# A change to a kernel

A Trainium2 kernel in raw Bass. Each change is traced through the code before it is run; then its result is given, and at the end why.

## The inputs

From the reference program:

~~~python
kernel_name = 'mk_decoder_preln_d2_seqx_r8_05be36'
~~~

The reference program's inputs, by name, type and shape:

~~~text
x: float32 [16, 64, 256]
ctx_1024: float32 [16, 64, 128]
mask_BxS2_bf1: bool [16, 64]
L0_attn_W_in: float32 [1280, 256]
L0_attn_W_dt: float32 [512, 128]
L0_attn_b_dt: float32 [512]
L0_attn_conv_w: float32 [512, 1, 4]
L0_attn_conv_b: float32 [512]
L0_attn_A_log: float32 [512, 16]
L0_attn_D_param: float32 [512]
L0_attn_W_out: float32 [256, 512]
L0_xattn_Wq: float32 [256, 2048]
L0_xattn_Wk: float32 [128, 2048]
L0_xattn_Wv: float32 [128, 2048]
L0_xattn_Wo: float32 [2048, 256]
L0_xattn_gq: float32 [128]
L0_xattn_gk: float32 [128]
L0_ffn_w_router: float32 [2, 256]
L0_ffn_w_fc: float32 [2, 1024, 256]
L0_ffn_w_proj: float32 [2, 256, 1024]
L1_attn_Wqkv: float32 [768, 256]
L1_attn_b_qkv: float32 [768]
L1_attn_Wout: float32 [256, 256]
L1_attn_b_out: float32 [256]
L1_xattn_Wq: float32 [256, 2048]
L1_xattn_Wk: float32 [128, 1024]
L1_xattn_Wv: float32 [128, 1024]
L1_xattn_Wo: float32 [2048, 256]
L1_ffn_w_gate: float32 [1024, 256]
L1_ffn_w_up: float32 [1024, 256]
L1_ffn_w_down: float32 [256, 1024]
~~~

## The kernel

This version passes the check below. Parts that the changes do not touch are left out, as marked.

~~~python
from contextlib import ExitStack
import concourse.bass as bass
from concourse import mybir
F32 = mybir.dt.float32
BF16 = mybir.dt.bfloat16
U8 = mybir.dt.uint8
ALU = mybir.AluOpType
ACT = mybir.ActivationFunctionType
AX = mybir.AxisListType
B, S, D = 16, 64, 256
TOK = B * S
NT = TOK // 128
KH = D // 128
HALF = TOK // 2
EPS = 1e-5
DI, DXB, DST, DCONV, DTR = 512, 64, 16, 4, 128
NK = DI // 128
CD, HD, NH = 128, 128, 16
NKV = 8
HID = 1024
HB = HID // 128
HDS = D // NH
M_X, M_B, M_C, M_DT = DI, DI + 2 * 128, DI + 2 * 128 + DXB, 2 * DI + 2 * 128 + DXB
M_COLS = M_DT + DTR
MAGIC = 1.5 * 2.0 ** 23
NEG = -1e30
QSCALE = float(HD) ** -0.5
LOG1P_SPLIT = 2.0 ** -8
SHARED = (3, 8, 14)
class Counted:
    def __init__(self, sem):
        self.sem, self.n = sem, 0
    def on(self, ins):
        ins.then_inc(self.sem, 1)
        self.n += 1
        return ins
def work_turns(order):
    seen, turns = {"act": 0, "dve": 0}, {}
    for w, (job, by) in enumerate(order):
        seen[by] += 1
        turns[job] = (w, by, seen[by])
    return turns
def program(nc, io, out):
    ctx = ExitStack()
    with ctx:
        def sb(name, shape, dt=F32):
            return ctx.enter_context(nc.sbuf_tensor(name, shape, dt))
        sems = {}
        def sem(name):
            if name not in sems:
                sems[name] = ctx.enter_context(nc.semaphore(name))
            return sems[name]
        ident = sb("ident", [128, 128])
        identb = sb("identb", [128, 128], BF16)
        ones = sb("ones", [128, 128])
        sel_b = sb("sel_b", [96, 32, 128], BF16)
        x = sb("x", [128, NT, D])
        xn = sb("xn", [128, NT, D])
        xnT = sb("xnT", [128, KH, TOK])
        ctxT = sb("ctxT", [128, TOK])
        ctxn = sb("ctxn", [128, NT, CD])
        stats = sb("stats", [128, NT, 6])
        mv = sb("mv", [128, NT, 2])
        rstd = sb("rstd", [128, NT])
        small = sb("small", [128, 160])
        parity = sb("parity", [128, 2])
        qb_half = sb("qb_half", [128, 2, 2])
        a_log = sb("a_log", [128, NK, DST])
        mpar = sb("mpar", [128, NK, 8])
        qkb = sb("qkb", [128, 4])
        ps = ctx.enter_context(nc.psum_tensor("ps", [128, 8, 512], F32))
        region = {"A": sb("region_a", [128, 48 * 256]), "B": sb("region_b", [128, 48 * 256]),
                  "C": sb("region_c", [128, 64 * 256]), "D": sb("region_d", [128, 4 * 256])}
        m_brows = nc.dram_tensor("m_brows", (NK * DST, TOK), F32).ap()
        m_rows = [nc.dram_tensor(f"m_rows{k}", (128, TOK), F32).ap() for k in range(NK)]
        def view(name, kb, shape, dt=F32, rows=128):
            size = 4 if dt == F32 else 2 if dt == BF16 else 1
            n = 1
            for d in shape:
                n *= d
            a = int(kb * 256)
            words = n * size // 4
            v = region[name][0:rows, a:a + words]
            if dt != F32:
                v = v.bitcast(dt)
            if len(shape) == 2:
                v = v.rearrange("p (a b) -> p a b", b=shape[1])
            if len(shape) == 3:
                v = v.rearrange("p (a b c) -> p a b c", b=shape[1], c=shape[2])
            return v
        eps_col = small[:, 0:1]
        one_col = small[:, 1:2]
        half_col, thr_col = small[:, 6:7], small[:, 7:8]
        gq_col, gk_col, g_col = small[:, 3:4], small[:, 4:5], small[:, 5:6]
        head_rows = small[:, 44:48]
        m_win = view("B", 0, [KH, M_COLS])
        m_wdt = view("B", 14, [DI])
        m_wout = view("B", 16, [NK, D])
        m_sb = view("B", 20, [2, TOK], BF16, 96)
        m_rowsT = view("B", 24, [TOK])
        m_cb = [view("B", 32, [TOK]), view("B", 36, [TOK]), view("C", 12, [TOK])]
        m_part = [view("B", 40 + 2 * i, [TOK], BF16) for i in range(3)]
        m_rest, m_dtl, m_e, m_ln, m_pos, m_acc = [view("A", 4 * i, [TOK]) for i in range(6)]
        m_below, m_sq, m_poly = m_rest, view("B", 40, [TOK]), view("B", 44, [TOK])
        m_wconv = view("B", 12, [NK, 128])
        m_xs = view("D", 0, [B, S])
        m_da = [view(r, kb, [B, S]) for r, kb in (("C", 0), ("C", 4), ("A", 24))]
        m_h = [view("C", kb, [TOK]) for kb in (8, 16, 20)]
        m_hc = [view(r, kb, [TOK]) for r, kb in (("C", 24), ("C", 28), ("B", 28))]
        m_u = view("C", 32, [NK, TOK])
        m_delta = [view("C", 48 + 4 * i, [B, S]) for i in range(2)]
        m_du = view("C", 56, [TOK])
        m_braw = view("A", 28, [TOK])
        m_bb = [xn[:, 4 * i:4 * i + 4, :].rearrange("p t n -> p (t n)") for i in range(2)]
        m_zs = view("C", 60, [TOK])
        wq = view("A", 0, [KH, NH * HD])
        wk = view("A", 16, [NH * HD])
        wvT = view("A", 24, [NH, CD])
        wo = view("A", 32, [NH, D])
        wqT1 = view("A", 0, [NH, D])
        wkT1 = view("A", 16, [NKV, CD])
        wvT1 = view("A", 20, [NKV, CD])
        wo1 = view("A", 24, [NH, D])
        wvo = view("C", 0, [NH, D])
        k_sq = view("C", 16, [4, HALF])
        q_sq = view("C", 24, [4, HALF])
        k_T = view("C", 32, [4, HALF])
        k_rn = [view("D", 0, [4, S * 4]), view("B", 32, [4, S * 4])]
        q_rows = view("B", 41, [HALF])
        wqk = view("C", 16, [NH, KH, CD])
        mask_add = view("C", 32, [B // 2, S])
        mask_f = view("C", 36, [B // 2, S])
        q_T = view("C", 40, [4, HALF])
        sm_t = view("C", 48, [B, S])
        sm_e = view("C", 52, [B, S])
        mask_u8 = view("C", 60, [B, S], U8)
        o_T = view("C", 56, [4, HALF])
        p_T = view("B", 44, [4, 256])
        f_fc = view("B", 0, [KH, 2 * HID])
        f_proj = view("B", 16, [2 * HB, D])
        f_neg = [view("C", 32 + 2 * i, [HALF]) for i in range(2)]
        f_leaky = [view("C", 36 + 2 * i, [HALF]) for i in range(2)]
        f_act = [view("C", 40 + 2 * i, [HALF]) for i in range(4)]
        f_router = view("B", 40, [KH, 2])
        a_wqkv = view("B", 32, [KH, 3 * D])
        a_wout = view("B", 38, [KH, D])
        a_bias = view("A", 40, [NH, S])
        a_bv = view("A", 44, [D])
        a_bo = view("A", 45, [D])
        a_qh = [view("C", 8 * i, [KH, TOK]) for i in range(2)]
        a_k = view("C", 16, [KH, TOK])
        a_v = view("C", 24, [NT, D])
        a_t = [view("C", 32 + 4 * i, [4, 4, S]) for i in range(2)]
        a_e = [view("C", 40 + 4 * i, [4, 4, S]) for i in range(2)]
        a_pT = [view("C", 48 + 4 * i, [4, 2, 128]) for i in range(2)]
        a_top = view("C", 56, [4, 4])
        a_den = view("C", 57, [NT, NH])
        a_o = view("B", 24, [NT, D])
        a_oT = view("D", 0, [KH, HALF])
        def a_heads(i):
            return slice(4 * (i % 4), 4 * (i % 4) + 4)
        def ln_bank(ln, g):
            return tiles2(2 + g % 2 if ln == 3 else g)
        t_w = [view("B", 8 * i, [2048]) for i in range(3)]
        t_wq = [view("B", kb, [2048], BF16) for kb in (24, 28, 40)]
        t_gate_q = t_wq[0].rearrange("p (k n) -> p k n", k=KH)
        t_up_q = t_wq[1].rearrange("p (k n) -> p k n", k=KH)
        t_down_q = t_wq[2].rearrange("p (k n) -> p k n", k=HB)
        t_xr = view("C", 16, [NT, D])
        t_xq = view("C", 24, [NT, D], BF16)
        t_xqT = view("C", 28, [KH, TOK], BF16)
        t_h = [view("C", 32 + 4 * i, [HID]) for i in range(2)]
        t_gate = [view("C", 40 + 4 * i, [HID]) for i in range(2)]
        t_hq = [view("C", 48 + 2 * i, [HID], BF16) for i in range(2)]
        t_r = [view("C", 56 + 4 * i, [HID]) for i in range(2)]
        t_hqT = [view("C", 2 * i, [HB, 128], BF16) for i in range(2)]
        magic_col, unmagic_col = small[:, 40:41], small[:, 41:42]
        def tiles2(a):
            return ps[:, a, :].rearrange("p (t n) -> p t n", t=2)
        def pair(a):
            return ps[:, a:a + 2, :].rearrange("p a n -> p (a n)")
        def shared(u):
            return u % DST in SHARED
        def shared_no(u):
            return len(SHARED) * (u // DST) + SHARED.index(u % DST)
        def own_products(u):
            return sum(not shared(v) for v in range(u + 1))
        def inputs(u):
            return pair(2 * (u % 2))
        PROJ_ORDER = [("low rank", 0), ("B", 0), ("dt", 0), ("x", 0), ("C", 0), ("conv", 0)]
        for k in range(NK):
            if k < NK - 1:
                PROJ_ORDER += [("dt", k + 1), ("C", k + 1)] + [("x", 1)] * (k == 1) + [("conv", k + 1)]
            PROJ_ORDER += [("z", k)]
        def proj_no(what, k):
            return PROJ_ORDER.index((what, k)) + 1
        PROJ_PAIR = {"x": 4, "C": 6, "dt": 0, "conv": 4}
        def proj_pair(what, k):
            return PROJ_PAIR[what] if k == 0 and what != "z" else 6
        def paired(layer, it):
            return int(layer == 0 and it < 7)
        def head_order(layer):
            order = []
            if layer == 1:
                order += [(("wvo", i, 0), "act") for i in range(NH // 2)]
                order += [(("wqk", i, 0), "act") for i in range(NH // 2)]
            for it in range(8 + 1):
                if it < 8:
                    for a in range(4):
                        order += [(("q", it, a), "act")]
                        if layer == 0:
                            order += [(("k", it, a), "act")]
                            if it < 2:
                                order += [(("wvo", 4 * it + a, 0), "act")]
                    if layer == 0:
                        order += [(("ss", it, 0), "act"), (("ss", it, 1), "act"), (("qr", it, 0), "act")]
                if it >= 1:
                    order += [(("pT", it - 1, c), "dve") for c in range(2)]
                if it < 8 and layer == 0:
                    order += [(("qn", it, 0), "act")]
                if it >= 1:
                    order += [(("o", it - 1, n), "act") for n in range(2 * paired(layer, it - 1), 4)]
            return order
        TURNS = [work_turns(head_order(0)), work_turns(head_order(1))]
        block = ctx.enter_context(nc.Block())
        @block.sync
        def _(sp):
            def load(dst, src, name):
                sp.dma_start(dst, src).then_inc(sem(name), 16)
            for g in range(4):
                load(x[:, 2 * g:2 * g + 2, :], io["x"][:, 2 * g:2 * g + 2, :], f"ld_rows{g}")
            load(ident[:, :], io["ident"], "ld_ident")
            for k in range(KH):
                load(m_win[:, k, :], io["m_win"][:, k, :], "ld_win")
            load(m_wdt, io["m_wdt"], "ld_m")
            load(mpar[:, :, :], io["mpar"], "ld_par")
            load(a_log[:, :, :], io["a_log"], "ld_par")
            load(m_wconv, io["m_wconv"], "ld_m")
            load(sel_b[:, :, :], io["sel_b"], "ld_m")
            for dst, name in ((ones, "ones"), (identb, "identb"), (parity, "parity")):
                load(dst[:], io[name], "ld_const")
            load(small[:, 3:5], io["g"], "ld_const")
            load(qkb[:, :], io["a_bqk"], "ld_const")
            load(m_wout, io["m_wout"], "ld_wout")
            load(wo, io["x0_wo"], "ld_x0")
            load(ctxT[:, :], io["ctxT"], "ld_x0")
            load(ctxn[:, :, :], io["ctxn"], "ld_x0")
            def store_rows(k):
                sp.wait_ge(sem("m_cT"), k + 1)
                sp.dma_start(m_rows[k], m_rowsT).then_inc(sem("st_rows"), 16)
            sp.wait_ge(sem("m_parts"), 1)
            for part in range(3):
                for a in range(2):
                    load(m_sb[32 * part:32 * part + 32, a, :], m_part[part][32 * a:32 * a + 32, :], "ld_sb")
            sp.wait_ge(sem("m_braw"), 1)
            sp.dma_start(m_brows, m_braw[0:64]).then_inc(sem("st_brows"), 16)
            store_rows(0)
            for u in range(NK * DST):
                k, n = u // DST, u % DST
                if n == 0:
                    sp.wait_ge(sem("st_rows"), 16 * (k + 1))
                if n == DST - 3 and k < NK - 1:
                    store_rows(k + 1)
                if u >= 3:
                    sp.wait_ge(sem("m_hc"), u - 2)
                if u + 2 < NK * DST and shared(u + 2):
                    j = shared_no(u + 2)
                    if j == 0:
                        sp.wait_ge(sem("st_brows"), 16)
                    if j >= 2:
                        sp.wait_ge(sem("m_put"), j - 1)
                    load(m_bb[j % 2], m_brows[u + 2:u + 3].partition_broadcast(128), f"ld_bb{j % 2}")
                load(m_cb[u % 3], m_rows[k][8 * n:8 * n + 8].partition_broadcast(DST), f"ld_cb{u % 3}")
                if k == NK - 1 and n >= 2 and n < DST - 2:
                    if n == 2:
                        sp.wait_ge(sem("m_delta"), NK)
                        sp.wait_ge(sem("m_u"), NK)
                    piece = slice(HALF * (n % 4), HALF * (n % 4) + HALF)
                    if n < 6:
                        load(wk[:, piece], io["x0_wk"][:, piece], "ld_xqk")
                    else:
                        load(wq[:, n // 4 % 2, piece], io["x0_wq"][:, n // 4 % 2, piece], "ld_xqk")
            sp.wait_ge(sem("m_scan"), NK * DST - 1)
            sp.wait_ge(sem("st_brows"), 16)
            load(wvT, io["x0_wvT"], "ld_x0")
            sp.wait_ge(sem("ln_xn"), 2 * NT)
            for name, dst in (("f_router", f_router), ("f_fc", f_fc), ("f_proj", f_proj)):
                load(dst, io[name], "ld_f")
            sp.wait_ge(sem("ln_xn"), 3 * NT)
            load(a_wqkv, io["a_wqkv"], "ld_a")
            load(a_wout, io["a_wout"], "ld_a")
            load(mask_u8, io["mask"].partition_broadcast(128), "ld_x1m")
            load(a_bias, io["a_bias"], "ld_a")
            load(a_bv, io["a_bv"].partition_broadcast(128), "ld_a")
            load(a_bo, io["a_bo"].partition_broadcast(128), "ld_a")
            for name, dst in (("x1_wvT", wvT1), ("x1_wo", wo1), ("x1_wqT", wqT1), ("x1_wkT", wkT1)):
                load(dst, io[name], "ld_x1")
            sp.wait_ge(sem("f_h"), 4 * HB)
            for i, name in enumerate(("t_gate", "t_up")):
                load(t_w[i], io[name], "ld_t")
            sp.wait_ge(sem("f_pr"), 4 * HB)
            load(t_w[2], io["t_down"], "ld_t")
            for t in range(NT):
                sp.wait_ge(sem("y_done"), t + 1)
                sp.dma_start(out[:, t, :], x[:, t, :]).then_inc(sem("st_out"), 16)
            sp.wait_ge(sem("st_out"), 16 * NT)
        @block.gpsimd
        def _(pool):
            step = Counted(sem("pool_step"))
            def softplus_product(k):
                pool.wait_ge(sem("m_sq"), k)
                pool.tensor_tensor(m_poly, m_poly, m_sq, ALU.mult).then_inc(sem("m_pa"), 1)
            def softplus_poly(k):
                pool.wait_ge(sem("m_pa"), k)
                pool.tensor_tensor(m_poly, m_poly, m_e, ALU.add).then_inc(sem("m_pb"), 1)
            def softplus_sum(k):
                pool.wait_ge(sem("m_sel"), k)
                if k >= 2:
                    pool.wait_ge(sem("m_da"), DST * (k - 1))
                pool.tensor_tensor(m_delta[k % 2].rearrange("p b t -> p (b t)"), m_pos, m_ln, ALU.add)\
                    .then_inc(sem("m_delta"), 1)
            def gate(k):
                pool.wait_ge(sem("m_yd"), k + 1)
                pool.wait_ge(sem("m_zs"), k + 1)
                pool.tensor_tensor(m_u[:, k, :], m_u[:, k, :], m_zs, ALU.mult).then_inc(sem("m_yg"), 1)
            for u in range(NK * DST - 1):
                k, n = u // DST, u % DST
                pool.wait_ge(sem("m_scan"), u + 1)
                pool.wait_ge(sem(f"ld_cb{u % 3}"), 16 * (u // 3 + 1))
                if u >= 3:
                    pool.wait_ge(sem("m_y"), u - 2)
                pool.tensor_tensor(m_hc[u % 3], m_h[u % 3], m_cb[u % 3], ALU.mult).then_inc(sem("m_hc"), 1)
                if u + 2 < NK * DST and shared(u + 2):
                    j = shared_no(u + 2)
                    pool.wait_ge(sem("m_du"), (u + 2) // DST + 1)
                    pool.wait_ge(sem(f"ld_bb{j % 2}"), 16 * (j // 2 + 1))
                    pool.tensor_tensor(m_bb[j % 2], m_bb[j % 2], m_du, ALU.mult).then_inc(sem("m_pd"), 1)
                if n == 4 and k >= 1:
                    gate(k - 1)
                if k < NK - 1:
                    if n == 7:
                        softplus_product(k + 1)
                    if n == 9:
                        softplus_poly(k + 1)
                    if n == 12:
                        softplus_sum(k + 1)
            pool.wait_ge(sem("ld_a"), 80)
            pool.wait_ge(sem("ln_xn"), 4 * NT)
            pool.tensor_tensor(x[:, :, :], x[:, :, :], a_bo.unsqueeze(1).to_broadcast([128, NT, D]), ALU.add)\
                .then_inc(sem("a_bo"), 1)
            pool.wait_ge(sem("t_ws"), 1)
            pool.wait_ge(sem("x1_mask"), 1)
            pool.wait_ge(sem("a_otr"), 4)
            for i in range(3):
                for c in range(4):
                    w = t_w[i][:, HALF * c:HALF * c + HALF]
                    step.on(pool.tensor_scalar(w, w, small[:, 19 + i:20 + i], 1.0, ALU.mult, ALU.min))
                    pool.wait_ge(step.sem, step.n)
                    step.on(pool.tensor_scalar(w, w, -1.0, MAGIC, ALU.max, ALU.add))
                    pool.wait_ge(step.sem, step.n)
                    pool.tensor_scalar(t_wq[i][:, HALF * c:HALF * c + HALF], w, MAGIC, None, ALU.subtract)\
                        .then_inc(sem("t_wq"), 1)
        @block.scalar
        def _(act):
            step = Counted(sem("act_step"))
            def after(ins):
                step.on(ins)
                act.wait_ge(step.sem, step.n)
            def ln_rstd(ln, g):
                act.wait_ge(sem("ln_var"), 4 * ln + g + 1)
                r = rstd[:, 2 * g:2 * g + 2]
                after(act.activation(r, mv[:, 2 * g:2 * g + 2, 1], ACT.Ln, bias=eps_col))
                act.activation(r, r, ACT.Exp, scale=-0.5).then_inc(sem("ln_rstd"), 1)
            def ln_turned(ln, g):
                act.wait_ge(sem("ln_tr"), 4 * ln + g + 1)
                act.activation(xnT[:, :, 256 * g:256 * g + 256], ln_bank(ln, g), ACT.Copy).then_inc(sem("ln_T"), 1)
            def norm_rows(ln):
                for g in range(4):
                    ln_rstd(ln, g)
                for g in range(4):
                    ln_turned(ln, g)
            def exp_tables():
                act.preload_act_table_set("natural_log_exp_and_others")
            exp_tables()
            act.wait_ge(sem("ready"), 1)
            norm_rows(0)
            act.wait_ge(sem("ld_par"), 32)
            act.activation(a_log[:, :, :], a_log[:, :, :], ACT.Exp).then_inc(sem("m_aexp"), 1)
            def done(what, k):
                act.wait_ge(sem("m_proj"), proj_no(what, k))
                return pair(proj_pair(what, k))
            def part0(src, rows):
                act.activation(m_part[0][0:rows], src[0:rows], ACT.Copy).then_inc(sem("m_p0"), 1)
            def part1(rows):
                act.wait_ge(sem("m_r1"), 1)
                act.activation(m_part[1][0:rows], m_rest[0:rows], ACT.Copy).then_inc(sem("m_p1"), 1)
            def c_rows(k):
                src = done("C", k)
                if k >= 1:
                    act.wait_ge(sem("st_rows"), 16 * k)
                act.activation(m_rowsT, src, ACT.Copy).then_inc(sem("m_cT"), 1)
            def step_in(k):
                src = done("dt", k)
                act.wait_ge(sem("m_b2"), 1)
                if k >= 1:
                    act.wait_ge(sem("m_delta"), k)
                act.activation(m_pos, src, ACT.Relu, bias=mpar[:, k, 7:8])
                act.activation(m_e, src, ACT.Abs, bias=mpar[:, k, 7:8]).then_inc(sem("m_ax"), 1)
            def step_exp(k):
                act.wait_ge(sem("m_ax"), k + 1)
                act.activation(m_e, m_e, ACT.Exp, scale=-1.0).then_inc(sem("m_ex"), 1)
            def step_log(k):
                act.wait_ge(sem("m_ex"), k + 1)
                act.activation(m_ln, m_e, ACT.Ln, bias=one_col).then_inc(sem("m_ln"), 1)
            def step_poly(k):
                act.activation(m_poly, m_e, ACT.Identity, scale=1.0 / 3.0, bias=half_col)
                act.activation(m_sq, m_e, ACT.Square).then_inc(sem("m_sq"), 1)
            def step_below(k):
                act.activation(m_below, m_e, ACT.Relu, scale=-1.0, bias=thr_col).then_inc(sem("m_below"), 1)
            def lags(q, parts=range(DCONV)):
                src = done("x", q).rearrange("p (b t) -> p b t", t=S)
                if q:
                    act.wait_ge(sem("m_conv"), 1)
                for lag in parts:
                    rows = slice(32 * lag, 32 * lag + 32)
                    last = act.activation(m_xs[rows, :, lag:], src[rows, :, :S - lag], ACT.Copy)
                if parts[-1] == DCONV - 1:
                    last.then_inc(sem("m_xs"), 1)
            def convolved(k):
                act.activation(m_acc, done("conv", k), ACT.Identity, bias=mpar[:, k, 4:5]).then_inc(sem("m_conv"), 1)
            def channels(k):
                act.wait_ge(sem("m_conv"), k)
                act.activation(m_u[:, k, :], m_acc, ACT.Silu).then_inc(sem("m_u"), 1)
            act.wait_ge(sem("m_proj"), 1)
            act.activation(m_dtl, pair(0), ACT.Copy).then_inc(sem("m_dtl"), 1)
            act.wait_ge(sem("m_proj"), 2)
            part0(pair(2), 64)
            step_in(0)
            part1(64)
            step_exp(0)
            act.activation(m_braw[0:64], pair(2)[0:64], ACT.Copy).then_inc(sem("m_braw"), 1)
            step_log(0)
            act.wait_ge(sem("m_pad"), 1)
            lags(0)
            act.activation(m_u[:, 0, :], done("conv", 0), ACT.Silu, bias=mpar[:, 0, 4:5]).then_inc(sem("m_u"), 1)
            exp_tables()
            for u in range(NK * DST):
                k, n = u // DST, u % DST
                if n == 0:
                    act.wait_ge(sem("m_delta"), k + 1)
                if u >= 3:
                    act.wait_ge(sem("m_scan"), u - 2)
                act.activation(m_da[u % 3][:, :, 1:S], m_delta[k % 2][:, :, 1:S], ACT.Exp,
                               scale=a_log[:, k, n:n + 1]).then_inc(sem("m_da"), 1)
                if shared(u):
                    j = shared_no(u)
                    act.wait_ge(sem("m_pd"), j + 1)
                    act.wait_ge(sem("m_scan"), u - 1)
                    act.activation(inputs(u), m_bb[j % 2], ACT.Copy).then_inc(sem("m_put"), 1)
                if k < NK - 1:
                    if n == 2:
                        step_in(k + 1)
                    if n == 3:
                        step_exp(k + 1)
                    if n == 4:
                        step_log(k + 1)
                    if n == 5:
                        step_poly(k + 1)
                    if n == 6:
                        c_rows(k + 1)
                    if n == 7:
                        step_below(k + 1)
                    if n in (9, 10) and k == 1:
                        lags(1, (2 * n - 18, 2 * n - 17))
                    if n == 12:
                        convolved(k + 1)
                    if n == DST - 1:
                        channels(k + 1)
                if n == (DST - 1 if k < NK - 1 else 7):
                    z = done("z", k)
                    act.wait_ge(sem("m_yg"), k)
                    if k < NK - 1:
                        act.wait_ge(sem("m_delta"), k + 2)
                    act.activation(m_zs, z, ACT.Silu).then_inc(sem("m_zs"), 1)
                    exp_tables()
            def cross(layer, beside):
                turns, tag = TURNS[layer], f"x{layer}"
                filled, freed = sem(tag + "_filled"), sem(tag + "_free_act")
                def bank(job):
                    w = turns[job][0]
                    act.wait_ge(filled, w + 1)
                    return ps[:, 6 + w % 2, :]
                def folded(i):
                    b = bank(("wvo", i, 0))
                    act.activation(wvo[:, 2 * i:2 * i + 2, :].rearrange("p a n -> p (a n)"), b,
                                   ACT.Copy).then_inc(freed, 1)
                if layer == 1:
                    for i in range(NH // 2):
                        folded(i)
                        beside(-1, f"fold {i}")
                    for i in range(NH // 2):
                        b = bank(("wqk", i, 0))
                        act.activation(wqk[:, 2 * i:2 * i + 2].rearrange("p a b c -> p (a b c)"), b,
                                       ACT.Copy).then_inc(freed, 1)
                        beside(-1, f"wqk {i}")
                def exps(it):
                    act.wait_ge(sem(tag + "_shift"), it + 1)
                    act.activation(sm_e, sm_t, ACT.Exp).then_inc(sem(tag + "_exp"), 1)
                def queries(it, a):
                    b = bank(("q", it, a))
                    if layer == 0:
                        act.activation(q_sq[:, a, :], b, ACT.Square)
                        act.activation(q_T[:, a, :], b, ACT.Copy, scale=g_col).then_inc(freed, 1)
                    else:
                        act.activation(q_T[:, a, :], b, ACT.Copy).then_inc(freed, 1)
                def keys(it, a):
                    b = bank(("k", it, a))
                    act.activation(k_sq[:, a, :], b, ACT.Square)
                    act.activation(k_T[:, a, :], b, ACT.Copy).then_inc(freed, 1)
                def key_norms(it):
                    for c in range(2):
                        b = bank(("ss", it, c))
                        if c == 0 and it >= 2:
                            act.wait_ge(sem("x0_t"), it - 1)
                        rn = k_rn[it % 2][:, 2 * c:2 * c + 2, :].rearrange("p a n -> p (a n)")
                        act.activation(rn, b, ACT.Ln, scale=1.0 / HD, bias=eps_col).then_inc(freed, 1)
                        act.wait_ge(freed, turns[("ss", it, c)][2])
                        act.activation(rn, rn, ACT.Exp, scale=-0.5).then_inc(sem("x0_rk"), 1)
                    act.activation(q_rows, bank(("qr", it, 0)), ACT.Copy).then_inc(freed, 1)
                def query_norms(it):
                    b = bank(("qn", it, 0))
                    lnq = small[:, 96:112]
                    act.activation(lnq, b[:, 0:16], ACT.Ln, scale=1.0 / HD, bias=eps_col).then_inc(freed, 1)
                    act.wait_ge(freed, turns[("qn", it, 0)][2])
                    if it >= 1:
                        act.wait_ge(sem("x0_raw"), it)
                    act.activation(small[:, 112:128], lnq, ACT.Exp, scale=-0.5).then_inc(sem("x0_rq"), 1)
                def contexts(it):
                    if paired(layer, it):
                        act.wait_ge(sem(tag + "_c"), it + 1)
                    for n in range(4):
                        own = paired(layer, it) and n < 2
                        b = ps[:, 4 + n, :] if own else bank(("o", it, n))
                        act.activation(o_T.rearrange("p a (t s n) -> p t s a n", s=2, n=S)[:, n],
                                       b.rearrange("p (s a n) -> p s a n", s=2, a=4), ACT.Copy)\
                            .then_inc(sem(tag + "_c_free") if own else freed, 1)
# ... lines 547 to 564 left out
            def hidden_squared(n):
                act.wait_ge(sem("f_leaky"), n + 1)
                if n >= 4:
                    act.wait_ge(sem("f_pr"), n - 3)
                act.activation(f_act[n % 4], f_leaky[n % 2], ACT.Square).then_inc(sem("f_act"), 1)
            def route_exp(half):
                cs = slice(4 * half, 4 * half + 4)
                act.wait_ge(sem("f_ld"), half + 1)
                act.activation(small[:, 24:32][:, cs], small[:, 16:24][:, cs], ACT.Exp, scale=-1.0)\
                    .then_inc(sem("f_e"), 1)
# ... lines 575 to 626 left out
            def a_exps(i):
                act.wait_ge(sem("a_shift"), i + 1)
                if i >= 2:
                    act.wait_ge(sem("a_tr"), 2 * (i - 1))
                    act.wait_ge(sem("a_den"), i - 1)
                act.activation(a_e[i % 2], a_t[i % 2], ACT.Exp).then_inc(sem("a_exp"), 1)
            def a_turned(i):
                if i >= 2:
                    act.wait_ge(sem("a_ctx"), i - 1)
                for c in range(2):
                    act.wait_ge(sem("a_tr"), 2 * i + c + 1)
                    act.activation(a_pT[i % 2][:, 2 * c:2 * c + 2].rearrange("p a b c -> p (a b c)"), ps[:, 6 + c, :],
                                   ACT.Copy).then_inc(sem("a_pT"), 1)
            def a_rows_turned(half):
                for g in range(2):
                    act.wait_ge(sem("a_otr"), 2 * half + g + 1)
                    act.activation(a_oT[:, :, 256 * g:256 * g + 256], tiles2(2 * half + g), ACT.Copy)\
                        .then_inc(sem("a_oT"), 1)
            def weight_sum(i):
                act.wait_ge(sem("ld_t"), 48)
                if i:
                    act.wait_ge(sem("t_abs"), i)
                act.activation(t_wq[2], t_w[i], ACT.Abs, accum_out=small[:, 13 + i:14 + i]).then_inc(sem("t_abs"), 1)
# ... lines 650 to 675 left out
            def beside_x1(it, at):
                if (it, at) == (-1, "fold 3"):
                    a_rows_turned(1)
                if (it, at) == (-1, "wqk 3"):
                    ln_rstd(4, 2)
                    ln_rstd(4, 3)
                if (it, at) == (0, "head 1"):
                    ln_turned(4, 2)
                    ln_turned(4, 3)
            cross(1, beside_x1)
            def last_rstd(g):
                act.wait_ge(sem("ln_var"), 4 * 5 + g + 1)
                r = rstd[:, 2 * g:2 * g + 2]
                after(act.activation(r, mv[:, 2 * g:2 * g + 2, 1], ACT.Ln, bias=eps_col))
                act.activation(r, r, ACT.Exp, scale=-0.5).then_inc(sem("ln_rstd"), 1)
            def rounded_rows(g):
                act.wait_ge(sem("t_xs"), g)
                for t in (2 * g, 2 * g + 1):
                    last = act.activation(t_xr[:, t, :], xn[:, t, :], ACT.Identity, scale=small[:, 32 + t:33 + t],
                                          bias=magic_col)
                last.then_inc(sem("t_xr"), 1)
            def small_rows(g):
                act.wait_ge(sem("t_xc"), g)
                act.activation(t_xq[:, 2 * g:2 * g + 2, :], t_xr[:, 2 * g:2 * g + 2, :], ACT.Identity,
                               bias=unmagic_col).then_inc(sem("t_xq"), 1)
            def turned_rows(g):
                act.wait_ge(sem("t_xtr"), g + 1)
                act.activation(t_xqT[:, :, 256 * g:256 * g + 256],
                               ps[:, 4 + g, 0:256].bitcast(BF16).rearrange("p (k n) -> p k n", k=KH), ACT.Copy)\
                    .then_inc(sem("t_xT"), 1)
# ... lines 706 to 745 left out
        def _(pe):
            def ln_turn(ln, g):
                pe.wait_ge(sem("ln_xn"), 8 * ln + 2 * g + 2)
                for k in range(KH):
                    for a in range(2):
                        last = pe.transpose(ln_bank(ln, g)[:, k, 128 * a:128 * a + 128],
                                            xn[:, 2 * g + a, 128 * k:128 * k + 128], ident[:, :])
                last.then_inc(sem("ln_tr"), 1)
            def norm_rows(ln):
                for g in range(4):
                    ln_turn(ln, g)
                pe.wait_ge(sem("ln_T"), 4 * ln + 4)
# ... lines 758 to 760 left out
            def project(pair_at, lhs, rows=128, rhs=None, halves=KH, cs=(0, 1)):
                for c in cs:
                    for k in range(halves):
                        last = pe.matmul(ps[0:rows, pair_at + c, :], lhs(k),
                                         (rhs if rhs is not None else xnT[:, k, :])[:, c * HALF:c * HALF + HALF],
                                         start=(k == 0), stop=(k == halves - 1))
                if cs[-1] == 1:
                    last.then_inc(sem("m_proj"), 1)
            def steps(k, cs=(0, 1)):
                project(proj_pair("dt", k), lambda _: m_wdt[:, 128 * k:128 * k + 128], 128, m_dtl, 1, cs)
            def columns(what, k, cs=(0, 1)):
                a = {"x": M_X, "C": M_C, "z": 0}[what] + 128 * k
                project(proj_pair(what, k), lambda kh: m_win[:, kh, a:a + 128], cs=cs)
            def convolve(k, cs=(0, 1)):
                pe.wait_ge(sem("m_xs"), k // 2 + 1)
                project(proj_pair("conv", k), lambda _: m_wconv[:, k, :], 128, m_xs.rearrange("p b t -> p (b t)"), 1,
                        cs)
# ... lines 778 to 797 left out
            def add_state(u):
                k, n = u // DST, u % DST
                pe.wait_ge(sem("m_hc"), u + 1)
                if u == 0:
                    pe.wait_ge(sem("m_u"), 1)
                elif n == 0:
                    pe.wait_ge(sem("m_yd"), k)
                for c in range(2):
                    last = pe.matmul(ps[:, 4 + c, :], ident[:, :], m_hc[u % 3][:, c * HALF:c * HALF + HALF],
                                     start=(n == 0), stop=(n == DST - 1))
                last.then_inc(sem("m_y"), 1)
            def out_rows(t, k):
                at = tiles2(6 + t // 2 if t < 4 else t // 2)[:, t % 2, :]
                return pe.matmul(at, m_u[:, k, 128 * t:128 * t + 128], m_wout[:, k, :], start=(k == 0 and t % 2 == 0),
                                 stop=(k == NK - 1), skip_group_check=True)
            put_b(0)
            for u in range(NK * DST):
                k, n = u // DST, u % DST
                if u + 1 < NK * DST and not shared(u + 1):
                    put_b(u + 1)
                if u >= 2:
# ... lines 819 to 872 left out
                def bank(job):
                    w = turns[job][0]
                    if w >= 2:
                        by, n = by_turn[w - 2]
                        pe.wait_ge(sem(f"{tag}_free_{by}"), n)
                    return ps[:, 6 + w % 2, :]
                filled = sem(tag + "_filled")
                wv_h, wo_h = (wvT, wo) if layer == 0 else (wvT1, wo1)
                def fold(i):
                    b = bank(("wvo", i, 0))
                    for a in range(2):
                        h = 2 * i + a
                        last = pe.matmul(b[:, 256 * a:256 * a + 256], wv_h[:, h if layer == 0 else h // 2, :],
                                         wo_h[:, h, :], start=True, stop=True)
                    last.then_inc(filled, 1)
# ... lines 888 to 900 left out
                def cols(it):
                    return slice(it // 4 * HALF, it // 4 * HALF + HALF)
                def queries(it, a):
                    h = 4 * (it % 4) + a
                    b = bank(("q", it, a))
                    for k in range(KH):
                        w = wq[:, k, HD * h:HD * h + HD] if layer == 0 else wqk[:, h, k, :]
                        last = pe.matmul(b, w, xnT[:, k, cols(it)], start=(k == 0), stop=(k == KH - 1))
                    last.then_inc(filled, 1)
                def keys(it, a):
                    h = 4 * (it % 4) + a
                    pe.matmul(bank(("k", it, a)), wk[:, HD * h:HD * h + HD], ctxT[:, cols(it)],
                              start=True, stop=True).then_inc(filled, 1)
                def key_squares(it):
                    for c in range(2):
                        b = bank(("ss", it, c))
                        pe.wait_ge(sem("x0_free_act"), turns[("k", it, 2 * c + 1)][2])
                        for a in range(2):
                            for r in range(2):
                                sq = k_sq[:, 2 * c + a, :].rearrange("p (j r k) -> p r j k", r=2, k=S)[:, r]
                                last = pe.matmul(b[64 * r:64 * r + 64, 256 * a:256 * a + 256], ones[:, 0:64], sq,
                                                 start=True, stop=True)
                        last.then_inc(filled, 1)
                def query_squares(it):
                    b = bank(("qr", it, 0))
                    for a in range(4):
                        last = pe.matmul(b[32 * a:32 * a + 32, :], ones[:, 0:32], q_sq[:, a, :], start=True, stop=True)
                    last.then_inc(filled, 1)
                def query_norms(it):
                    b = bank(("qn", it, 0))
                    pe.wait_ge(sem("x0_free_act"), turns[("qr", it, 0)][2])
                    for t in range(4):
                        last = pe.matmul(b[:, t:t + 13:4], q_rows[:, 128 * t:128 * t + 128], head_rows,
                                         start=True, stop=True)
                    last.then_inc(filled, 1)
# ... lines 936 to 953 left out
                def turn_probs(it):
                    pe.wait_ge(sem(tag + "_p"), it + 1)
                    for c in range(2):
                        b = bank(("pT", it, c))
                        for m in range(4):
                            at = 8 * c + 2 * m
                            last = pe.transpose(b[:, 128 * m:128 * m + 128],
                                                sm_t[:, at:at + 2, :].rearrange("p a b -> p (a b)"), ident[:, :])
                        last.then_inc(filled, 1)
# ... lines 963 to 966 left out
                    def half_batch(b, r, m, s):
                        mov = p_T[64 * r:64 * r + 64, :, 128 * m + S * s:128 * m + S * s + S]
                        return pe.matmul(b.rearrange("p (s a q) -> p s a q", s=2, a=4)[:, s],
                                         ctxn[64 * r:64 * r + 64, 4 * (it // 4) + 2 * m + s, :], mov,
                                         start=True, stop=True)
# ... lines 972 to 981 left out
                def project_out(it, t):
                    if t == 0:
                        pe.wait_ge(sem(tag + "_free_act"), turns[("o", it, 3)][2])
                    for a in range(4):
                        last = pe.matmul(tiles2(2 * (it // 4) + t // 2)[:, t % 2, :], o_T[:, a, 128 * t:128 * t + 128],
                                         wvo[:, 4 * (it % 4) + a, :], start=(it % 4 == 0 and a == 0 and t % 2 == 0),
                                         stop=(it % 4 == 3 and a == 3), skip_group_check=True)
                    if t % 2 and it % 4 == 3:
                        last.then_inc(sem(tag + "_out"), 1)
# ... lines 991 to 1095 left out
            def a_values(half):
                for j in (2 * half, 2 * half + 1):
                    for s in range(2):
                        for r in range(2):
                            b = 4 * j + 2 * r + s
                            for k in range(KH):
                                last = pe.matmul(tiles2(j)[64 * r:64 * r + 64, s, :], xnT[:, k, S * b:S * b + S],
                                                 a_wqkv[:, k, 2 * D:3 * D], start=(k == 0), stop=(k == KH - 1))
                    last.then_inc(sem("a_vproj"), 1)
# ... lines 1105 to 1148 left out
            def a_turn_rows(half):
                pe.wait_ge(sem("a_o"), 2 * half + 2)
                for g in (2 * half, 2 * half + 1):
                    for k in range(KH):
                        for a in range(2):
                            last = pe.transpose(tiles2(g)[:, k, 128 * a:128 * a + 128],
                                                a_o[:, 2 * g + a, 128 * k:128 * k + 128], ident[:, :])
                    last.then_inc(sem("a_otr"), 1)
            def a_out(half):
                for g in (2 * half, 2 * half + 1):
                    pe.wait_ge(sem("a_oT"), g + 1)
                    for t in range(2):
                        at = 256 * (g % 2) + 128 * t
                        for k in range(KH):
                            last = pe.matmul(tiles2(g)[:, t, :], a_oT[:, k, at:at + 128], a_wout[:, k, :],
                                             start=(k == 0), stop=(k == KH - 1))
                    last.then_inc(sem("a_out"), 1)
# ... lines 1166 to 1226 left out
            def turn_rows(g):
                pe.wait_ge(sem("t_xq"), g + 1)
                xt = ps[:, 4 + g, 0:256].bitcast(BF16).rearrange("p (k n) -> p k n", k=KH)
                for k in range(KH):
                    for a in range(2):
                        last = pe.transpose(xt[:, k, 128 * a:128 * a + 128],
                                            t_xq[:, 2 * g + a, 128 * k:128 * k + 128], identb[:, :])
                last.then_inc(sem("t_xtr"), 1)
            def widen(t, w, at, name):
                for c in range(2):
                    for k in range(KH):
                        last = pe.matmul(ps[:, at + c, :], t_xqT[:, k, 128 * t:128 * t + 128],
                                         w[:, k, 512 * c:512 * c + 512], start=(k == 0), stop=(k == KH - 1))
                last.then_inc(sem(name), 1)
# ... lines 1241 to 1280 left out
        def _(dve):
            step = Counted(sem("dve_step"))
            def after(ins):
                step.on(ins)
                dve.wait_ge(step.sem, step.n)
            def ln_add(ln, g, ready=None):
                if ready is not None:
                    dve.wait_ge(ready, g + 1)
                    src = tiles2(6 + g) if ln == 1 and g < 2 else tiles2(g)
                    after(dve.tensor_tensor(x[:, 2 * g:2 * g + 2, :], src, x[:, 2 * g:2 * g + 2, :], ALU.add))
                for t in (2 * g, 2 * g + 1):
                    last = dve.bn_stats(stats[:, t, :], x[:, t, :])
                after(last)
                for t in (2 * g, 2 * g + 1):
                    last = dve.bn_aggr(mv[:, t, :], stats[:, t, :])
                last.then_inc(sem("ln_var"), 1)
            def ln_scale(ln, g):
                dve.wait_ge(sem("ln_rstd"), 4 * ln + g + 1)
                for t in (2 * g, 2 * g + 1):
                    dve.tensor_scalar(xn[:, t, :], x[:, t, :], mv[:, t, 0:1], rstd[:, t:t + 1],
                                      ALU.subtract, ALU.mult).then_inc(sem("ln_xn"), 1)
            def norm_rows(ln, ready=None):
                for g in range(4):
                    if ln == 0:
                        dve.wait_ge(sem(f"ld_rows{g}"), 16)
                    ln_add(ln, g, ready)
                    if g >= 1:
                        ln_scale(ln, g - 1)
                ln_scale(ln, 3)
# ... lines 1310 to 1327 left out
            def rest_of(src, rows):
                dve.wait_ge(sem("m_p0"), 1)
                dve.tensor_tensor(m_rest[0:rows], src[0:rows], m_part[0][0:rows], ALU.subtract)\
                    .then_inc(sem("m_r1"), 1)
            def last_part(rows):
                dve.wait_ge(sem("m_r1"), 1)
                dve.wait_ge(sem("m_p1"), 1)
                dve.tensor_tensor(m_part[2][0:rows], m_rest[0:rows], m_part[1][0:rows], ALU.subtract)\
                    .then_inc(sem("m_parts"), 1)
# ... lines 1337 to 1348 left out
            def select_log(k):
                dve.wait_ge(sem("m_ln"), k + 1)
                dve.wait_ge(sem("m_below"), k)
                dve.wait_ge(sem("m_pb"), k)
                dve.copy_predicated(m_ln, m_below.bitcast(mybir.dt.uint32), m_poly).then_inc(sem("m_sel"), 1)
            def skip(k):
                dve.wait_ge(sem("m_y"), DST * (k + 1))
                dve.scalar_tensor_tensor(out=m_u[:, k, :], in0=m_u[:, k, :], scalar=mpar[:, k, 5:6], in1=pair(4),
                                         op0=ALU.mult, op1=ALU.add).then_inc(sem("m_yd"), 1)
# ... lines 1358 to 1360 left out
            for u in range(NK * DST):
                k, n = u // DST, u % DST
                if n == 0:
                    dve.wait_ge(sem("m_u"), k + 1)
                    dve.wait_ge(sem("m_delta"), k + 1)
                    if k >= 1:
                        dve.wait_ge(sem("m_scan"), u)
                        dve.wait_ge(sem("m_pd"), len(SHARED) * k)
                    dve.tensor_tensor(m_du, m_delta[k % 2].rearrange("p b t -> p (b t)"), m_u[:, k, :],
                                      ALU.mult).then_inc(sem("m_du"), 1)
                    dve.wait_ge(sem("m_du"), k + 1)
                if shared(u):
                    dve.wait_ge(sem("m_put"), shared_no(u) + 1)
                else:
                    dve.wait_ge(sem("m_b"), own_products(u))
                    dve.tensor_tensor(inputs(u), inputs(u), m_du, ALU.mult).then_inc(sem("m_dbu"), 1)
                    dve.wait_ge(sem("m_dbu"), own_products(u))
                dve.wait_ge(sem("m_da"), u + 1)
# ... lines 1379 to 1404 left out
                def bank(job):
                    w = turns[job][0]
                    dve.wait_ge(filled, w + 1)
                    return ps[:, 6 + w % 2, :]
                top, den = small[:, 128:144], small[:, 144:160]
                def over_keys(col16):
                    return col16.unsqueeze(2).to_broadcast([128, B, S])
# ... lines 1412 to 1455 left out
            def route(half):
                c = slice(4 * half, 4 * half + 4)
                dve.wait_ge(sem("f_logit"), half + 1)
                after(dve.tensor_copy(dlt[:, c], lg[:, :, 0]))
                dve.tensor_tensor(dlt[:, c], dlt[:, c], lg[:, :, 1], ALU.subtract).then_inc(sem("f_diff"), 1)
                dve.wait_ge(sem("f_diff"), half + 1)
                after(dve.tensor_scalar(mag[:, c], dlt[:, c], -1.0, None, ALU.mult))
                dve.tensor_tensor(mag[:, c], mag[:, c], dlt[:, c], ALU.max).then_inc(sem("f_ld"), 1)
                after(dve.tensor_scalar(pick[:, c], dlt[:, c], 0.0, None, ALU.is_ge))
            def route_weights(half):
                c = slice(4 * half, 4 * half + 4)
                dve.wait_ge(sem("f_e"), half + 1)
                after(dve.tensor_scalar(sig[:, c], sig[:, c], 1.0, None, ALU.add))
                after(dve.reciprocal(sig[:, c], sig[:, c]))
                after(dve.tensor_tensor(w_e[0][:, c], sig[:, c], pick[:, c], ALU.mult))
                after(dve.tensor_tensor(w_e[1][:, c], sig[:, c], w_e[0][:, c], ALU.subtract))
            def leaky(n):
                h = ps[:, 4 + n % 4, :]
                dve.wait_ge(sem("f_h"), n + 1)
                after(dve.tensor_scalar(f_neg[n % 2], h, 0.0, -0.5, ALU.min, ALU.mult))
                if n >= 2:
                    dve.wait_ge(sem("f_act"), n - 1)
                dve.tensor_tensor(f_leaky[n % 2], h, f_neg[n % 2], ALU.add).then_inc(sem("f_leaky"), 1)
            def add_expert(done):
                c, e = (done - 1) // 2, (done - 1) % 2
                dve.wait_ge(sem("f_pr"), HB * done)
                for t in range(4):
                    tt = 4 * c + t
                    last = dve.scalar_tensor_tensor(out=x[:, tt, :], in0=tiles2(2 * e + t // 2)[:, t % 2, :],
                                                    scalar=w_e[e][:, tt:tt + 1], in1=x[:, tt, :],
                                                    op0=ALU.mult, op1=ALU.add)
                last.then_inc(sem("f_x"), 1)
                dve.wait_ge(sem("f_x"), done)
            def beside_x0(it, at):
                if (it, at) == (5, "end"):
                    ln_add(2, 0, sem("x0_out"))
                    ln_add(2, 1, sem("x0_out"))
                if (it, at) == (6, "divide"):
                    ln_scale(2, 0)
                    ln_scale(2, 1)
                if (it, at) == (7, "end"):
                    route(0)
                if (it, at) == (8, "turned"):
                    leaky(0)
# ... lines 1500 to 1537 left out
            def a_values(half):
                for j in (2 * half, 2 * half + 1):
                    dve.wait_ge(sem("a_vproj"), j + 1)
                    dve.tensor_tensor(a_v[:, 2 * j:2 * j + 2, :], tiles2(j),
                                      a_bv.unsqueeze(1).to_broadcast([128, 2, D]), ALU.add).then_inc(sem("a_v"), 1)
# ... lines 1543 to 1554 left out
            def a_sums(i):
                half = i // 4
                dve.wait_ge(sem("a_exp"), i + 1)
                dve.tensor_reduce(a_den.rearrange("p j h -> p h j")[:, a_heads(i), 4 * half:4 * half + 4], a_e[i % 2],
                                  AX.X, ALU.add).then_inc(sem("a_den"), 1)
# ... lines 1560 to 1613 left out
            def added_rows(g):
                dve.wait_ge(sem("x1_out"), g + 1)
                after(dve.tensor_tensor(x[:, 2 * g:2 * g + 2, :], tiles2(g), x[:, 2 * g:2 * g + 2, :], ALU.add))
                for t in (2 * g, 2 * g + 1):
                    last = dve.bn_stats(stats[:, t, :], x[:, t, :])
                after(last)
                for t in (2 * g, 2 * g + 1):
                    last = dve.bn_aggr(mv[:, t, :], stats[:, t, :])
                last.then_inc(sem("ln_var"), 1)
# ... lines 1623 to 1636 left out
            def row_scales(g):
                c = slice(2 * g, 2 * g + 2)
                dve.tensor_scalar(g_sc[:, c], xs[:, c], ws[:, 0:1], None, ALU.mult)
                dve.tensor_scalar(u_sc[:, c], xs[:, c], ws[:, 1:2], None, ALU.mult).then_inc(sem("t_sc"), 1)
            def clipped_rows(g):
                c = slice(2 * g, 2 * g + 2)
                dve.wait_ge(sem("t_xr"), g)
                dve.tensor_scalar(t_xr[:, c, :], t_xr[:, c, :], MAGIC + 127.0, MAGIC - 128.0, ALU.min, ALU.max)\
                    .then_inc(sem("t_xc"), 1)
# ... lines 1646 to 1691 left out
    def kparts(a):
        return a.reshape(-1, 128, a.shape[1]).transpose(1, 0, 2)
    def heads(a, n):
        return a.reshape(n, 128, a.shape[1]).transpose(1, 0, 2)
    w = i["L0_attn_W_in"]
    cut = np.cumsum([DI, DXB, DXB, DI])
    z, xb, bm, cm, dt = np.split(w, cut, axis=0)
    def grouped(a):
        return a.reshape((NK, 8, DST) + a.shape[1:]).swapaxes(1, 2).reshape(a.shape)
# ... lines 1701 to 1704 left out
    def chan(a):
        return grouped(a).reshape(NK, 128, -1).transpose(1, 0, 2)
# ... lines 1707 to 1752 left out
def kernel(**inputs):
# ... lines 1754 to 1758 left out
    for name, a in layouts({k: np.asarray(v) for k, v in inputs.items()}).items():
        arrays[f"in_{name}"] = a
        io[name] = nc.dram_tensor(f"in_{name}", a.shape, mybir.dt.from_np(a.dtype), kind="ExternalInput").ap()
    out = nc.dram_tensor("out_x", (128, NT, D), F32, kind="ExternalOutput").ap()
# ... lines 1763 to 1766 left out
~~~

## The check

Each version is built for the chip and then run in the instruction-level simulator with its race detector on. The run must end, and the outputs must be finite and agree with the reference within bounds. A version can fail by a data race, a semaphore race, a deadlock, NaN or inf, wrong values, a read of memory that it has not written, or a refusal by the build. The simulator fills memory that was never written with NaN and refuses most reads of bytes that still belong to an earlier tile.

## Change 1, to the kernel above

~~~diff
--- before.py
+++ after.py
@@ -263,13 +263,13 @@
                     store_rows(k + 1)
                 if u >= 3:
                     sp.wait_ge(sem("m_hc"), u - 2)
-                if u + 2 < NK * DST and shared(u + 2):
-                    j = shared_no(u + 2)
+                if u + 4 < NK * DST and shared(u + 4):
+                    j = shared_no(u + 4)
                     if j == 0:
                         sp.wait_ge(sem("st_brows"), 16)
                     if j >= 2:
                         sp.wait_ge(sem("m_put"), j - 1)
-                    load(m_bb[j % 2], m_brows[u + 2:u + 3].partition_broadcast(128), f"ld_bb{j % 2}")
+                    load(m_bb[j % 2], m_brows[u + 4:u + 5].partition_broadcast(128), f"ld_bb{j % 2}")
                 load(m_cb[u % 3], m_rows[k][8 * n:8 * n + 8].partition_broadcast(DST), f"ld_cb{u % 3}")
                 if k == NK - 1 and n >= 2 and n < DST - 2:
                     if n == 2:
@@ -330,9 +330,9 @@
                 if u >= 3:
                     pool.wait_ge(sem("m_y"), u - 2)
                 pool.tensor_tensor(m_hc[u % 3], m_h[u % 3], m_cb[u % 3], ALU.mult).then_inc(sem("m_hc"), 1)
-                if u + 2 < NK * DST and shared(u + 2):
-                    j = shared_no(u + 2)
-                    pool.wait_ge(sem("m_du"), (u + 2) // DST + 1)
+                if u + 3 < NK * DST and shared(u + 3):
+                    j = shared_no(u + 3)
+                    pool.wait_ge(sem("m_du"), (u + 3) // DST + 1)
                     pool.wait_ge(sem(f"ld_bb{j % 2}"), 16 * (j // 2 + 1))
                     pool.tensor_tensor(m_bb[j % 2], m_bb[j % 2], m_du, ALU.mult).then_inc(sem("m_pd"), 1)
                 if n == 4 and k >= 1:
~~~

### Trace

1. Hunks in order.
   - Hunk 1 (sync queue, scan loop): the `m_bb[j % 2]` load moves from `shared(u + 2)` to `shared(u + 4)`. It touches `m_brows`, `m_bb` (which is `xn`), `ld_bb0`/`ld_bb1`, and the waits on `st_brows` and `m_put`.
   - Hunk 2 (gpsimd queue, scan loop): the product of `m_bb[j % 2]` and `m_du` moves from `shared(u + 2)` to `shared(u + 3)`. It touches `m_du`, `ld_bb*` and `m_pd`.

2. Shared steps. `SHARED = (3, 8, 14)` and `DST = 16`, with NK = 4, give u = 3, 8, 14, 19, 24, 30, 35, 40, 46, 51, 56, 62, numbered j = 0 to 11. Slot 0 takes even j and slot 1 takes odd j.

3. Hunk 1, trips by hand. The loop is `for u in range(NK * DST)`, so u starts at 0.
   - At u = 0, `u + 4` is 4, which is not shared.
   - At u = 1, 2 and 3 the targets are 5, 6 and 7, none shared.
   - At u = 4 the target is 8, so j = 1, into slot 1.
   - At u = 10 the target is 14, so j = 2, into slot 0.
   - At a middle trip, u = 31, the target is 35, j = 6.
   - At the last useful trip, u = 58, the target is 62, j = 11.

   Target 3 (j = 0) would need u = -1, which the loop never has. Before the change it was issued at u = 1. Is j = 0 loaded elsewhere? The sync block is printed whole, and its part before the loop loads `m_sb`, stores `m_brows` and calls `store_rows(0)`; it holds no `ld_bb0` load. The j = 0 load is gone, and the `if j == 0` wait on `st_brows` with it.

4. Hunk 2, first trip. At gpsimd u = 0 the queue waits for `m_scan` >= 1 and `ld_cb0` >= 16, then issues the `m_hc[0]` product, so `m_hc` reaches 1. Then `u + 3 = 3` is shared with j = 0. It waits for `m_du` >= 1, which the vector queue gives at its own u = 0, and for `ld_bb0` >= `16 * (0 // 2 + 1)` = 16. What can raise `ld_bb0` to 16? Only the j = 2 load, at sync u = 10.

5. Does sync reach u = 10? Each trip with u >= 3 has `sp.wait_ge(sem("m_hc"), u - 2)`. At u = 3 it needs `m_hc` >= 1, which is met. At u = 4 it needs `m_hc` >= 2. That second increment belongs to gpsimd u = 1, which sits behind the wait of step 4 in the same queue. Sync therefore stops at u = 4, before even the j = 1 load. Had it got further, u = 10 also needs `m_put` >= 1, and `m_put` comes after `m_pd` >= 1, which the blocked product would give. The cycle closes twice.

6. Can another queue free it? The scalar queue at u = 3 waits for `m_pd` >= 1, and the vector queue at u = 3 waits for `m_put` >= 1; both only wait on the blocked product. The tensor queue's `add_state(1)` waits for `m_hc` >= 2. Nothing printed gives `ld_bb0` an increment outside sync. Parts of the scalar, tensor and vector programs are left out, but the diff does not touch them.

7. Slot reuse for later loads, had the first one existed. The load for j waits for `m_put` >= j - 1, meaning the copy of j - 2 out of the same slot has completed. For j = 2 at u = 10 that is one put, and for j = 3 at u = 15 it is two puts, those of u = 3 and u = 8. The overwrite is ordered in both cases, so the earlier issue does no harm by itself.

8. `m_du` at block edges. Target 19 is computed at gpsimd u = 16 and waits for `m_du` >= 2, since `19 // 16 + 1` is 2. The vector queue overwrites `m_du` at u = 16 after `m_pd` >= 3, and target 14's product (gpsimd u = 11) has supplied the third. This is consistent.

9. Operand legality is unchanged: the product stays in SBUF and float32 on gpsimd, and the DMA still reads one row of `m_brows` broadcast to 128 partitions. The last row index reached is 62, within 64.

10. Weighing. The lookahead of 4 exceeds the first shared index 3, so the first load drops out while its consumer still waits for it. This is met on every schedule: gpsimd stalls at u = 0, sync at u = 4, scalar and vector at u = 3. No access to `m_bb` happens before the stall, so no stale read or race on it can come first. The forecast is a deadlock.

Verdict before the run: it deadlocks (chance of passing: 1 in 100).

### Result

The version deadlocked.

~~~text
DeadlockException: Deadlock detected!
simulate(): machine quiescent with 41 timeline(s) still parked — deadlock:
  core 0 I-2062: parked on SemWait { wait: SyncWait { sync_type: semaphore, id: 120, ant_name: Some("m_hc"), wait_mode: sem_ge_imm, wait_value: Some(2), wait_reg: None }, receive_overhead_ns: 29 }
  core 0 I-301: parked on SemWait { wait: SyncWait { sync_type: semaphore, id: 123, ant_name: Some("ld_bb0"), wait_mode: sem_ge_imm, wait_value: Some(16), wait_reg: None }, receive_overhead_ns: 35 }
  core 0 I-5693: parked on SemWait { wait: SyncWait { sync_type: semaphore, id: 122, ant_name: Some("m_put"), wait_mode: sem_ge_imm, wait_value: Some(1), wait_reg: None }, receive_overhead_ns: 11 }
[cut]
~~~

## Trying a fix

Steps 3 and 4 found it: `ld_bb0` >= 16 is gpsimd's wait at u = 0. `m_hc` >= 2 is sync's or `add_state(1)`'s, and `m_put` >= 1 the vector queue's at u = 3. The j = 0 load must precede the loop, after `st_brows` reaches 16.

~~~diff
--- before.py
+++ after.py
@@ -256,4 +256,6 @@
             sp.dma_start(m_brows, m_braw[0:64]).then_inc(sem("st_brows"), 16)
             store_rows(0)
+            sp.wait_ge(sem("st_brows"), 16)
+            load(m_bb[0], m_brows[SHARED[0]:SHARED[0] + 1].partition_broadcast(128), "ld_bb0")
             for u in range(NK * DST):
                 k, n = u // DST, u % DST
@@ -266,6 +268,4 @@
                 if u + 4 < NK * DST and shared(u + 4):
                     j = shared_no(u + 4)
-                    if j == 0:
-                        sp.wait_ge(sem("st_brows"), 16)
                     if j >= 2:
                         sp.wait_ge(sem("m_put"), j - 1)
~~~

The load restores `ld_bb0` to 16 for j = 0 and 32 for j = 2, and every later load follows the `st_brows` wait in the same queue. The risk is `xn` still being read when `m_bb[0]` is overwritten, but `m_braw` follows the projections, which follow the transposes. The j = 2 load still waits for `m_put` >= 1, after gpsimd's wait for j = 0. Left-out lines carry the small remaining doubt; a pass is expected. Chance of passing: 93 in 100.

The patched version passed the check.

The run confirms that the load before the loop cures the deadlock; it was not run on a chip. Removing the `if j == 0` wait changes nothing, because the first j that the loop meets is 1. Both lookaheads stay, though no run tested either hunk alone. The `st_brows` wait now also stands before the first `m_cb` load. `m_braw` follows only the first three projections, not all of them, but the projections do not read `xn`. The printed scalar program waits for `ln_tr` >= 4 in `norm_rows(0)` before it writes `m_braw`, which puts the transposes of `xn` first. That no other line uses `xn` during the scan rests on left-out lines.

## Why change 1 failed

The deciding rule is in the code: a semaphore wait needs an increment, and here none can come before it. Before the change both lookaheads were 2, below the first shared step 3, so every shared step had a trip that issued its load. A chip would hang too: the Trainium skill's page on debugging hangs names unsatisfiable semaphore waits as a cause (not run).

The trace in hindsight. The forecast was right, by the true cause. Step 3 decided it, and steps 4 and 5 gave the waits. Recounted, the twelve shared steps, the loads at u = 4, 10, 31 and 58, and the `m_put` and `m_du` thresholds hold. The claim that scalar and vector stop at u = 3 also relies on left-out tensor lines that supply their earlier inputs. The failing run did not reach the order claims of steps 7 and 8; the patched version, which keeps both lookaheads, ran through them and passed.

To carry over. When the lookahead of a load inside a loop is lengthened, check that the first target index is at least the new distance, or that a load before the loop covers it, while its consumer still waits for that load.
